# A change to a kernel

A Trainium2 kernel in Tile for eight cores. Each change is traced through the code before it is run; then its result is given, and at the end why.

## The inputs

From the reference program:

~~~python
kernel_name = 'mk_flamingo_gated_d1_seqx_r8_05314f'
~~~

The reference program's inputs, by name, type and shape, before any split over the cores:

~~~text
x: bfloat16 [8, 56, 128]
ctx_1024: bfloat16 [8, 1500, 128]
g_xattn: bfloat16 [1]
g_ffn: bfloat16 [1]
L0_xattn_w_q: bfloat16 [128, 1024]
L0_xattn_w_k: bfloat16 [128, 1024]
L0_xattn_w_v: bfloat16 [128, 1024]
L0_xattn_w_o: bfloat16 [1024, 128]
L0_ffn_router_w: bfloat16 [128, 14]
L0_ffn_rms_w: bfloat16 [14, 128]
L0_ffn_w1: bfloat16 [14, 128, 256]
L0_ffn_w2: bfloat16 [14, 256, 128]
L0_ffn_rms_w_s: bfloat16 [2, 128]
L0_ffn_w1_s: bfloat16 [2, 128, 256]
L0_ffn_w2_s: bfloat16 [2, 256, 128]
~~~

## The kernel

This version passes the check below.

~~~python
import concourse.bass as bass
import concourse.tile as tile
from concourse import mybir
F32 = mybir.dt.float32
BF16 = mybir.dt.bfloat16
ACT = mybir.ActivationFunctionType
ALU = mybir.AluOpType
AX = mybir.AxisListType
ET = mybir.EngineType
T = 56
D = 128
E_R = 14
E_S = 2
EPS_LN = 1e-5
EPS_RMS = 1.1920929e-07
EPS_GATE = 1e-9
def input_shard_spec():
    core = ("core_a", "core_b", "hbm")
    return {"x": (core, None, None), "ctx_1024": (core, None, None)}
def kernel(tc, ins, outs):
    nc = tc.nc
    with nc.allow_low_precision(reason="bf16 operands of matmuls"):
        with tc.sbuf_pool(name="sb", bufs=1) as sb, tc.psum_pool(name="ps", bufs=1) as ps:
            with tc.manual_schedule(engines={ET.PE, ET.Activation, ET.DVE, ET.SP}):
                _body(tc, nc, ins, outs[0], sb, ps)
def _body(tc, nc, ins, out, sb, ps):
    def st(shape, dt, name):
        return sb.tile(shape, dt, name=name)
    V, S, G, PE = nc.vector, nc.scalar, nc.gpsimd, nc.tensor
    x = st([T, D], BF16, "x")
    ctx = st([D, D], BF16, "ctx")
    wq = [st([D, 512], BF16, f"wq{c}") for c in range(2)]
    wk = [st([D, 512], BF16, f"wk{c}") for c in range(2)]
    wv = st([D, 1024], BF16, "wv")
    wo = st([D, 4, 2, D], BF16, "wo")
    w1 = st([D, 16, 256], BF16, "w1")
    w2 = st([D, 16, 256], BF16, "w2")
    rw = st([D, E_R], BF16, "rw")
    W1, W2 = ins["L0_ffn_w1"], ins["L0_ffn_w2"]
    W1S, W2S = ins["L0_ffn_w1_s"], ins["L0_ffn_w2_s"]
    nc.sync.dma_start(out=x[:], in_=ins["x"][0, :, :])
    nc.sync.dma_start(out=ctx[:], in_=ins["ctx_1024"][0, 0:D, :])
    for c in range(2):
        cs = slice(512 * c, 512 * c + 512)
        nc.sync.dma_start(out=wk[c][:], in_=ins["L0_xattn_w_k"][:, cs])
        nc.sync.dma_start(out=wq[c][:], in_=ins["L0_xattn_w_q"][:, cs])
    nc.sync.dma_start(out=wv[:], in_=ins["L0_xattn_w_v"][:, :])
    nc.sync.dma_start(out=wo[:], in_=ins["L0_xattn_w_o"][:, :].rearrange("(c p t) d -> p c t d", p=D, t=2))
    nc.sync.dma_start(out=rw[:], in_=ins["L0_ffn_router_w"][:, :])
    nc.sync.dma_start(out=w1[:, 0:2], in_=W1S[:, :, :].rearrange("e d f -> d e f"))
    for a in (0, 7):
        nc.sync.dma_start(out=w1[:, 2 + a:9 + a], in_=W1[a:a + 7, :, :].rearrange("e d f -> d e f"))
    nc.sync.dma_start(out=w2[:, 0:2], in_=W2S[:, :, :].rearrange("e (p c) d -> p e (c d)", c=2))
    for a in (0, 7):
        nc.sync.dma_start(out=w2[:, 2 + a:9 + a], in_=W2[a:a + 7, :, :].rearrange("e (p c) d -> p e (c d)", c=2))
    S.preload_act_table_set("natural_log_exp_and_others")
    identf = st([D, D], F32, "identf")
    mask = st([D, 2, 64], BF16, "mask")
    rmsw = st([16, D], BF16, "rmsw")
    gb = st([D, 2], BF16, "gb")
    V.memset(mask[:].rearrange("p a b -> p (a b)").bitcast(F32), 0.0)
    with tc.manual_schedule(engines={ET.Pool}):
        G.memset(identf[:], 0.0)
        G.affine_select(out=identf[:], in_=identf[:], compare_op=ALU.not_equal, fill=1.0,
                        base=0, pattern=[[-1, D]], channel_multiplier=1)
        G.affine_select(out=mask[:], in_=mask[:], compare_op=ALU.is_ge, fill=-100.0,
                        base=0, pattern=[[0, 2], [-1, 64]], channel_multiplier=1)
        G.dma_start(out=gb[:, 0:1], in_=ins["g_xattn"][:].unsqueeze(0).to_broadcast([D, 1]))
        G.dma_start(out=gb[:, 1:2], in_=ins["g_ffn"][:].unsqueeze(0).to_broadcast([D, 1]))
        G.dma_start(out=rmsw[0:2, :], in_=ins["L0_ffn_rms_w_s"][:, :])
        G.dma_start(out=rmsw[2:16, :], in_=ins["L0_ffn_rms_w"][:, :])
    warm = st([D, D], BF16, "warm")
    V.memset(warm[:].bitcast(F32), 0.0)
    def keep_warm(dst, n):
        for _ in range(n):
            PE.matmul(dst[:], warm[:], warm[:], start=True, stop=True)
    cst = st([T, 4], F32, "cst")
    e12 = EPS_LN * EPS_RMS / (1.0 + EPS_RMS)
    for j, v in enumerate((EPS_LN, e12, -0.5)):
        V.memset(cst[:, j:j + 1], v)
    eps1, eps12, mhalf = cst[:, 0:1], cst[:, 1:2], cst[:, 2:3]
    bones = st([D, 2], BF16, "bones")
    V.memset(bones[:], 0.0)
    V.memset(bones[0:64, 0:1], 1.0)
    V.memset(bones[64:128, 1:2], 1.0)
    kz = [st([D, 4, T], BF16, f"k{c}") for c in range(2)]
    vt = st([D, 4, 2, 64], BF16, "vt")
    i100 = st([D, 2, 64], BF16, "i100")
    i2 = st([D, T], BF16, "i2")
    r1 = st([D, 1], BF16, "r1")
    rb_ = st([D, 1], BF16, "r2b")
    xc = st([D, D], BF16, "xc")
    xc2 = st([D, D], BF16, "xc2")
    xct = st([D, D], BF16, "xct")
    me = st([D, E_R], BF16, "me")
    for t in (xc, r1, rb_, xc2, xct, me):
        V.memset(t[:], 0.0)
    ident = st([D, D], BF16, "ident")
    V.memset(vt[:, :, :, T:64], 0.0)
    i56f = identf[0:T, 0:T]
    i56 = ident[0:T, 0:T]
    i8 = st([D, T], BF16, "i8")
    V.tensor_scalar(i100[:], identf[:, None, 0:64].to_broadcast([D, 2, 64]), 100.0, None, ALU.mult)
    V.tensor_copy(ident[:], identf[:])
    V.tensor_scalar(i8[:], identf[:, 0:T], 0.125, None, ALU.mult)
    V.tensor_tensor(i2[:], identf[:, 0:T], identf[:, 64:64 + T], ALU.add)
    def stats(src, name):
        s6 = st([T, 6], F32, name + "6")
        mv = st([T, 2], F32, name + "mv")
        V.bn_stats(s6[:], src)
        V.bn_aggr(mv[:], s6[:])
        return mv
    def rsqrt(r, var, eps, name):
        l = st([T, 1], F32, name + "l")
        S.activation(l[:], var, ACT.Ln, bias=eps)
        S.activation(r, l[:], ACT.Exp, scale=-0.5)
    def mtile(shape, dt, name, bufs=2):
        return ps.tile(shape, dt, name=name, tag="m", bufs=bufs)
    sA = [ps.tile([D, 4, T], F32, name=f"s{c}", tag="s", bufs=2) for c in range(2)]
    sT = [ps.tile([D, 4, T], F32, name=f"st{c}", tag="t", bufs=2) for c in range(2)]
    def mask_s(c):
        PE.matmul(sA[c][:], i100[:].rearrange("p a b -> p (a b)"), mask[:, 0:1, 0:T].to_broadcast([D, 4, T]),
                  start=True, stop=False)
    def mask_t(c):
        PE.matmul(sT[c][:], mask[:].rearrange("q a k -> q (a k)"),
                  i100[:, 0:1, 0:T].to_broadcast([D, 4, T]), start=True, stop=False)
    mv1 = stats(x[:], "s1")
    V.tensor_scalar(xc[0:T], x[:], mv1[:, 0:1], None, ALU.subtract)
    fl0 = ps.tile([D, D], F32, name="fl0", tag="p", bufs=2)
    keep_warm(fl0, 9)
    mask_s(0)
    keep_warm(fl0, 4)
    ctp = mtile([D, T], F32, "ctp")
    PE.matmul(ctp[:], ctx[:], ident[:, 0:T], start=True, stop=True)
    rsqrt(r1[0:T], mv1[:, 1:2], eps1, "r1")
    ct = st([D, T], BF16, "ct")
    V.tensor_copy(ct[:], ctp[:])
    keep_warm(fl0, 3)
    xtp = mtile([D, T], F32, "xtp")
    PE.matmul(xtp[:], xc[:], ident[:, 0:T], start=True, stop=True)
    xt = st([D, T], BF16, "xt")
    V.tensor_copy(xt[:], xtp[:])
    mask_t(0)
    rbs = st([D, T], F32, "rbs")
    q = [st([D, 4, T], BF16, f"q{c}") for c in range(2)]
    def proj_k(c):
        kp = ps.tile([D, 4, T], F32, name=f"kp{c}", tag="p", bufs=2)
        for p in range(4):
            PE.matmul(kp[:, p, :], wk[c][:, p * D:(p + 1) * D], ct[:], start=True, stop=True)
        S.copy(kz[c][:], kp[:])
    def proj_q(c):
        qp = ps.tile([D, 4, T], F32, name=f"qp{c}", tag="p", bufs=2)
        for p in range(4):
            PE.matmul(qp[:, p, :], wq[c][:, p * D:(p + 1) * D], xt[:], start=True, stop=True)
        V.tensor_tensor(q[c][:], qp[:], rbs[:, None, :].to_broadcast([D, 4, T]), ALU.mult)
    lo_hi = (slice(0, 64), slice(64, 128))
    rows = (slice(0, T), slice(64, 64 + T))
    def scores(c):
        for p in range(4):
            for a in range(2):
                PE.matmul(sA[c][rows[a], p, :], q[c][lo_hi[a], p, :], kz[c][lo_hi[a], p, :],
                          start=False, stop=(p == 3))
    def scores_t(c):
        for p in range(4):
            for a in range(2):
                PE.matmul(sT[c][rows[a], p, :], kz[c][lo_hi[a], p, :], q[c][lo_hi[a], p, :],
                          start=False, stop=False)
    nm, e, pn = [None] * 2, [None] * 2, [None] * 2
    def negmax(c):
        nm[c] = st([D, 4], BF16, f"nm{c}")
        V.tensor_reduce(nm[c][:], sA[c][:], axis=AX.X, op=ALU.max, negate=True)
    def add_max(c):
        for p in range(4):
            for a in range(2):
                PE.matmul(sT[c][rows[a], p, :], nm[c][rows[a], p:p + 1].to_broadcast([T, T]), i2[rows[a], :],
                          start=False, stop=(p == 3))
    def expo(c):
        e[c] = st([D, 4, T], BF16, f"e{c}")
        S.activation(e[c][:], sT[c][:], ACT.Exp)
    def norm1(c):
        z = mtile([T, 8], F32, f"z{c}")
        for j in range(4):
            PE.matmul(z[:, 2 * j:2 * j + 2], e[c][:, j, :], bones[:], start=True, stop=True)
        r = st([T, 8], BF16, f"r{c}")
        V.reciprocal(r[:], z[:])
        return r
    def norm2(c, r):
        rb = ps.tile([D, 4, T], F32, name=f"rb{c}", tag="s", bufs=2)
        for a in range(2):
            for p in range(4):
                PE.matmul(rb[64 * a:64 * a + 64, p, :], r[:, 2 * p + a:2 * p + a + 1].to_broadcast([T, 64]), i56,
                          start=True, stop=True)
        pn[c] = st([D, 4, T], BF16, f"pn{c}")
        V.tensor_tensor(pn[c][:], e[c][:], rb[:], ALU.mult)
    proj_k(0)
    rbp = mtile([D, T], F32, "rbp")
    PE.matmul(rbp[:], r1[:].to_broadcast([D, D]), i8[:], start=True, stop=True)
    V.tensor_copy(rbs[:], rbp[:])
    flm = mtile([D, D], F32, "flm")
    keep_warm(flm, 1)
    proj_q(0)
    mask_s(1)
    keep_warm(flm, 1)
    mask_t(1)
    proj_k(1)
    proj_q(1)
    scores(0)
    negmax(0)
    scores_t(0)
    vp = ps.tile([D, 4, 2, T], F32, name="vp", tag="p", bufs=2)
    for c in range(4):
        for t in range(2):
            PE.matmul(vp[:, c, t, :], wv[:, 2 * D * c + t:2 * D * (c + 1):2], ct[:], start=True, stop=True)
    S.copy(vt[:, :, :, 0:T], vp[:])
    scores(1)
    negmax(1)
    add_max(0)
    expo(0)
    scores_t(1)
    u = [st([D, 4, D], BF16, f"u{k}") for k in range(2)]
    ups = [ps.tile([D, 4, D], F32, name=f"up{k}", tag="p", bufs=2) for k in range(2)]
    def make_u(cs):
        for c in cs:
            for t in range(2):
                for g in range(4):
                    r32 = slice(32 * g, 32 * g + 32)
                    PE.matmul(ups[g // 2][lo_hi[g % 2], c, :], vt[r32, c, t, :], wo[r32, c, t, :],
                              start=(t == 0), stop=(t == 1), tile_position=(32 * g, 64 * (g % 2)))
    make_u((0, 1))
    add_max(1)
    rr0 = norm1(0)
    expo(1)
    make_u((2, 3))
    for k in range(2):
        S.copy(u[k][:], ups[k][:])
    rr1 = norm1(1)
    norm2(0, rr0)
    norm2(1, rr1)
    rtp = mtile([D, 16], BF16, "rtp")
    PE.transpose(rtp[:], rmsw[:], ident[0:16, 0:16])
    rt = st([D, 16], BF16, "rt")
    S.copy(rt[:], rtp[:])
    rwx = st([D, 16, T], BF16, "rwx")
    G.tensor_copy(rwx[:], rt[:].unsqueeze(2).to_broadcast([D, 16, T]))
    fl3 = ps.tile([D, D], F32, name="fl3", tag="t", bufs=2)
    keep_warm(fl3, 2)
    tg = st([D, 2], F32, "tg")
    eg = st([D, 2], F32, "eg")
    S.activation(eg[:], gb[:], ACT.Exp, scale=2.0)
    V.tensor_scalar(eg[:], eg[:], 1.0, None, ALU.add)
    V.reciprocal(eg[:], eg[:])
    V.tensor_scalar(tg[:], eg[:], -2.0, 1.0, ALU.mult, ALU.add)
    o = ps.tile([T, D], F32, name="o", tag="s", bufs=2)
    for i, p in enumerate((0, 2, 1, 3, 4, 6, 5, 7)):
        PE.matmul(o[:], pn[p // 4][:, p % 4, :], u[p % 2][:, p // 2, :], start=(i == 0), stop=(i == 7))
    x2 = st([T, D], F32, "x2")
    V.scalar_tensor_tensor(x2[:], o[:], tg[0:T, 0:1], x[:], ALU.mult, ALU.add)
    fl4 = ps.tile([D, D], F32, name="fl4", tag="s", bufs=2)
    keep_warm(fl4, 16)
    mv2 = stats(x2[:], "s2")
    V.tensor_scalar(xc2[0:T], x2[:], mv2[:, 0:1], None, ALU.subtract)
    seen = st([D, 1], BF16, "seen")
    V.tensor_copy(seen[:], rwx[:, 0, 0:1])
    rsqrt(rb_[0:T], mv2[:, 1:2], eps12, "r2")
    S.preload_act_table_set("silu_and_others")
    htp = mtile([D, T], F32, "htp")
    PE.matmul(htp[:], xc2[:], ident[:, 0:T], start=True, stop=True)
    va = st([T, 1], F32, "va")
    ra_ = st([T, 1], F32, "r2a")
    G.tensor_tensor(va[:], mv2[:, 1:2], eps1, ALU.add)
    G.tensor_tensor(ra_[:], va[:], mhalf, ALU.pow)
    V.tensor_copy(xct[:, 0:T], htp[:])
    rbp2 = mtile([D, T], F32, "rbp2")
    PE.matmul(rbp2[:], rb_[:].to_broadcast([D, D]), ident[:, 0:T], start=True, stop=True)
    lp = mtile([D, E_R], F32, "lp")
    PE.matmul(lp[:], xct[:], rw[:], start=True, stop=True)
    ys = st([D, 16, T], BF16, "ys")
    ht = st([D, T], BF16, "ht")
    def scale_y(i):
        V.tensor_tensor(ys[:, 4 * i:4 * i + 4, :], ht[:, None, :].to_broadcast([D, 4, T]),
                        rwx[:, 4 * i:4 * i + 4, :], ALU.mult)
    keep_warm(fl4, 6)
    m8 = st([T, 8], F32, "m8")
    mid = st([T, 1], F32, "mid")
    dl = st([T, E_R], F32, "dl")
    sel = st([T, E_R], F32, "sel")
    uu = st([T, E_R], F32, "uu")
    th = st([T, E_R], F32, "th")
    V.tensor_tensor(ht[:], xct[:, 0:T], rbp2[:], ALU.mult)
    V.max(m8[:], lp[0:T])
    scale_y(0)
    V.tensor_scalar(mid[:], m8[:, 0:1], m8[:, 1:2], -0.5, ALU.add, ALU.mult)
    scale_y(1)
    lgm = st([T, E_R], F32, "lgm")
    V.tensor_scalar(lgm[:], lp[0:T], mid[:], ra_[:], ALU.add, ALU.mult)
    V.tensor_scalar(sel[:], lp[0:T], m8[:, 1:2], None, ALU.is_ge)
    S.activation(uu[:], lgm[:], ACT.Tanh)
    V.scalar_tensor_tensor(me[0:T], uu[:], 1.0, sel[:], ALU.add, ALU.mult)
    scale_y(2)
    V.tensor_scalar(dl[:], lp[0:T], m8[:, 0:1], ra_[:], ALU.subtract, ALU.mult)
    scale_y(3)
    hps, hs, hg = [], [], []
    def ffn1(i):
        hp = ps.tile([D, 4, 2, T], F32, name=f"hp{i}", tag="p" if i < 2 else "t", bufs=2)
        for j in range(4):
            for c in range(2):
                PE.matmul(hp[:, j, c, :], w1[:, 4 * i + j, c::2], ys[:, 4 * i + j, :], start=True, stop=True)
        hps.append(hp)
    gs3 = st([D, 4, T], BF16, "gs3")
    gbc = []
    def gates(lo, hi, tag):
        g = ps.tile([D, hi - lo, T], F32, name=f"g{lo}", tag=tag, bufs=2)
        for ex_ in range(lo, hi):
            PE.matmul(g[:, ex_ - lo, :], me[:, ex_ - 2:ex_ - 1].to_broadcast([D, D]), ident[:, 0:T],
                      start=True, stop=True)
        gbc.append(g)
    def silu(i):
        s = st([D, 4, 2, T], BF16, f"hs{i}")
        S.activation(s[:], hps[i][:], ACT.Silu)
        hs.append(s)
    ffn1(0)
    ffn1(1)
    gates(2, 8, "s")
    gates(8, 12, "s")
    ffn1(2)
    ffn1(3)
    silu(0)
    gates(12, 16, "p")
    S.activation(th[:], dl[:], ACT.Tanh, scale=0.5)
    silu(1)
    silu(2)
    S.copy(gs3[:], gbc[2][:])
    silu(3)
    osh = mtile([T, D], F32, "osh")
    for ex_ in range(2):
        for c in range(2):
            PE.matmul(osh[:], hs[0][:, ex_, c, :], w2[:, ex_, c * D:(c + 1) * D],
                      start=(ex_ + c == 0), stop=(ex_ + c == 2))
    dn = st([T, E_R], F32, "dn")
    ex = st([T, E_R], F32, "ex")
    junk = st([T, E_R], F32, "junk")
    zz = st([T, 2], F32, "zz")
    rd = st([T, 1], F32, "rd")
    rn = st([T, 1], F32, "rn")
    xs = st([T, D], F32, "xs")
    def gate(i):
        lo = 2 if i == 0 else 0
        g = st([D, 4, 2, T], BF16, f"hg{i}")
        gsrc = (gbc[0][:, 0:2, :], gbc[0][:, 2:6, :], gbc[1][:], gs3[:])[i]
        V.tensor_tensor(g[:, lo:], hs[i][:, lo:],
                        gsrc.unsqueeze(2).to_broadcast([D, 4 - lo, 2, T]), ALU.mult)
        hg.append(g)
    V.tensor_scalar(dn[:], th[:], -1.0, 1.0, ALU.mult, ALU.add)
    gate(0)
    V.reciprocal(dn[:], dn[:])
    gate(1)
    V.scalar_tensor_tensor(ex[:], th[:], 1.0, dn[:], ALU.add, ALU.mult, accum_out=zz[:, 0:1])
    gate(2)
    V.scalar_tensor_tensor(junk[:], ex[:], 1.0, sel[:], ALU.mult, ALU.mult, accum_out=zz[:, 1:2])
    gate(3)
    V.tensor_scalar(rd[:], zz[:, 0:1], EPS_GATE, zz[:, 1:2], ALU.mult, ALU.add)
    V.tensor_scalar(rn[:], zz[:, 1:2], tg[0:T, 1:2], 0.5, ALU.mult, ALU.mult)
    V.reciprocal(rd[:], rd[:])
    V.scalar_tensor_tensor(xs[:], osh[:], tg[0:T, 1:2], x2[:], ALU.mult, ALU.add)
    V.tensor_scalar(rd[:], rd[:], rn[:], None, ALU.mult)
    oro = mtile([T, D], F32, "oro")
    for ex_ in range(2, 16):
        for c in range(2):
            PE.matmul(oro[:], hg[ex_ // 4][:, ex_ % 4, c, :], w2[:, ex_, c * D:(c + 1) * D],
                      start=(ex_ == 2 and c == 0), stop=(ex_ == 15 and c == 1))
    mine = st([T, D], BF16, "mine")
    V.scalar_tensor_tensor(mine[:], oro[:], rd[:], xs[:], ALU.mult, ALU.add)
    every = st([T // 2, 8, 2, D], BF16, "every")
    with tc.collective(replica_groups=[list(range(8))], shared_outs=[every[:]], sems=1) as cc:
        (recv,) = cc.sems
        inc = 0
        for c in range(2):
            inc += cc.remote_dma_broadcast_einops(every[:, :, c, :], mine[c::2, :], remote_sem=recv,
                                                  repeat="R p f -> S p R f")
        cc.wait_inc(recv, inc, acquire=[every[:]])
    nc.sync.dma_start(out=out[:, :, :].rearrange("r (p c) f -> p r (c f)", c=2),
                      in_=every[:].rearrange("p r c f -> p r (c f)"))
~~~

## The check

Each version is built for the chip and then run in the instruction-level simulator with its race detector on. The run must end, and the outputs must be finite and agree with the reference within bounds. A version can fail by a data race, a semaphore race, a deadlock, NaN or inf, wrong values, a read of memory that it has not written, or a refusal by the build. The simulator fills memory that was never written with NaN and refuses most reads of bytes that still belong to an earlier tile. Tile gives a tile its slot at its first write; tiles of one tag take their slots in the order in which the code first writes them, while other ready work may be reordered; a deadlock over slots is found when the kernel is built. The race detector takes semaphore waits and drains, with what follows from them, as order. Queue order serves between TensorE's matmuls and transposes, except in the row-tile case below; on another engine it does not order a compute instruction's write after an earlier compute instruction's read, whatever the distance. It also counts as data races, when nothing orders them, two engines on one PSUM bank and 32-partition quadrant, reads included; two matmuls from different row tiles of one tiling mode into one bank and quadrant; and two Pool instructions in which different Q7 cores both read or both write the same 16 partitions, the cores being counted from each operand's start partition. A wait on an engine's compute instruction covers its earlier compute instructions. Most reads of SBUF or PSUM bytes last written under another tensor's name are refused, padding included.

## Change 1, to the kernel above

~~~diff
--- before.py
+++ after.py
@@ -58,6 +58,8 @@
     mask = st([D, 2, 64], BF16, "mask")
     rmsw = st([16, D], BF16, "rmsw")
     gb = st([D, 2], BF16, "gb")
+    xd = st([D, D], BF16, "xd")
+    hs = [st([D, 4, 2, 64], BF16, f"hs{i}") for i in range(4)]
     V.memset(mask[:].rearrange("p a b -> p (a b)").bitcast(F32), 0.0)
     with tc.manual_schedule(engines={ET.Pool}):
         G.memset(identf[:], 0.0)
@@ -69,12 +71,17 @@
         G.dma_start(out=gb[:, 1:2], in_=ins["g_ffn"][:].unsqueeze(0).to_broadcast([D, 1]))
         G.dma_start(out=rmsw[0:2, :], in_=ins["L0_ffn_rms_w_s"][:, :])
         G.dma_start(out=rmsw[2:16, :], in_=ins["L0_ffn_rms_w"][:, :])
+        G.memset(xd[:], 0.0)
+        for a in (0, 64):
+            G.dma_start(out=xd[a:a + T, :], in_=ins["x"][0, :, :])
+        for t in hs:
+            G.memset(t[:, :, :, T:64], 0.0)
     warm = st([D, D], BF16, "warm")
     V.memset(warm[:].bitcast(F32), 0.0)
     def keep_warm(dst, n):
         for _ in range(n):
             PE.matmul(dst[:], warm[:], warm[:], start=True, stop=True)
-    cst = st([T, 4], F32, "cst")
+    cst = st([D, 4], F32, "cst")
     e12 = EPS_LN * EPS_RMS / (1.0 + EPS_RMS)
     for j, v in enumerate((EPS_LN, e12, -0.5)):
         V.memset(cst[:, j:j + 1], v)
@@ -91,10 +98,13 @@
     rb_ = st([D, 1], BF16, "r2b")
     xc = st([D, D], BF16, "xc")
     xc2 = st([D, D], BF16, "xc2")
-    xct = st([D, D], BF16, "xct")
-    me = st([D, E_R], BF16, "me")
-    for t in (xc, r1, rb_, xc2, xct, me):
+    xcp = st([D, 192], BF16, "xcp")
+    xct = xcp[:, 64:64 + T]
+    pn = [st([D, 4, 64], BF16, f"pn{c}") for c in range(2)]
+    for t in (xc, r1, rb_, xc2, xcp):
         V.memset(t[:], 0.0)
+    for t in pn:
+        V.memset(t[:, :, T:64], 0.0)
     ident = st([D, D], BF16, "ident")
     V.memset(vt[:, :, :, T:64], 0.0)
     i56f = identf[0:T, 0:T]
@@ -105,8 +115,9 @@
     V.tensor_scalar(i8[:], identf[:, 0:T], 0.125, None, ALU.mult)
     V.tensor_tensor(i2[:], identf[:, 0:T], identf[:, 64:64 + T], ALU.add)
     def stats(src, name):
-        s6 = st([T, 6], F32, name + "6")
-        mv = st([T, 2], F32, name + "mv")
+        n = src.shape[0]
+        s6 = st([n, 6], F32, name + "6")
+        mv = st([n, 2], F32, name + "mv")
         V.bn_stats(s6[:], src)
         V.bn_aggr(mv[:], s6[:])
         return mv
@@ -132,7 +143,7 @@
     keep_warm(fl0, 4)
     ctp = mtile([D, T], F32, "ctp")
     PE.matmul(ctp[:], ctx[:], ident[:, 0:T], start=True, stop=True)
-    rsqrt(r1[0:T], mv1[:, 1:2], eps1, "r1")
+    rsqrt(r1[0:T], mv1[:, 1:2], eps1[0:T], "r1")
     ct = st([D, T], BF16, "ct")
     V.tensor_copy(ct[:], ctp[:])
     keep_warm(fl0, 3)
@@ -165,7 +176,7 @@
             for a in range(2):
                 PE.matmul(sT[c][rows[a], p, :], kz[c][lo_hi[a], p, :], q[c][lo_hi[a], p, :],
                           start=False, stop=False)
-    nm, e, pn = [None] * 2, [None] * 2, [None] * 2
+    nm, e = [None] * 2, [None] * 2
     def negmax(c):
         nm[c] = st([D, 4], BF16, f"nm{c}")
         V.tensor_reduce(nm[c][:], sA[c][:], axis=AX.X, op=ALU.max, negate=True)
@@ -190,8 +201,7 @@
             for p in range(4):
                 PE.matmul(rb[64 * a:64 * a + 64, p, :], r[:, 2 * p + a:2 * p + a + 1].to_broadcast([T, 64]), i56,
                           start=True, stop=True)
-        pn[c] = st([D, 4, T], BF16, f"pn{c}")
-        V.tensor_tensor(pn[c][:], e[c][:], rb[:], ALU.mult)
+        V.tensor_tensor(pn[c][:, :, 0:T], e[c][:], rb[:], ALU.mult)
     proj_k(0)
     rbp = mtile([D, T], F32, "rbp")
     PE.matmul(rbp[:], r1[:].to_broadcast([D, D]), i8[:], start=True, stop=True)
@@ -250,126 +260,130 @@
     V.tensor_scalar(eg[:], eg[:], 1.0, None, ALU.add)
     V.reciprocal(eg[:], eg[:])
     V.tensor_scalar(tg[:], eg[:], -2.0, 1.0, ALU.mult, ALU.add)
-    o = ps.tile([T, D], F32, name="o", tag="s", bufs=2)
+    o = ps.tile([D, D], F32, name="o", tag="s", bufs=2)
     for i, p in enumerate((0, 2, 1, 3, 4, 6, 5, 7)):
-        PE.matmul(o[:], pn[p // 4][:, p % 4, :], u[p % 2][:, p // 2, :], start=(i == 0), stop=(i == 7))
-    x2 = st([T, D], F32, "x2")
-    V.scalar_tensor_tensor(x2[:], o[:], tg[0:T, 0:1], x[:], ALU.mult, ALU.add)
+        for a in range(2):
+            PE.matmul(o[lo_hi[a], :], pn[p // 4][:, p % 4, :], u[p % 2][:, p // 2, :], start=(i == 0), stop=(i == 7))
+    x2 = st([D, D], F32, "x2")
+    rws = st([D, 7, 2], BF16, "rws")
+    for j in range(2):
+        V.tensor_copy(rws[:, :, 1 - j], rw[:].rearrange("p (a b) -> p a b", b=2)[:, :, j])
+    V.scalar_tensor_tensor(x2[:], o[:], tg[:, 0:1], xd[:], ALU.mult, ALU.add)
     fl4 = ps.tile([D, D], F32, name="fl4", tag="s", bufs=2)
     keep_warm(fl4, 16)
     mv2 = stats(x2[:], "s2")
-    V.tensor_scalar(xc2[0:T], x2[:], mv2[:, 0:1], None, ALU.subtract)
+    V.tensor_scalar(xc2[0:T], x2[0:T], mv2[0:T, 0:1], None, ALU.subtract)
     seen = st([D, 1], BF16, "seen")
     V.tensor_copy(seen[:], rwx[:, 0, 0:1])
-    rsqrt(rb_[0:T], mv2[:, 1:2], eps12, "r2")
+    rsqrt(rb_[0:T], mv2[0:T, 1:2], eps12[0:T], "r2")
     S.preload_act_table_set("silu_and_others")
     htp = mtile([D, T], F32, "htp")
     PE.matmul(htp[:], xc2[:], ident[:, 0:T], start=True, stop=True)
-    va = st([T, 1], F32, "va")
-    ra_ = st([T, 1], F32, "r2a")
+    va = st([D, 1], F32, "va")
+    ra_ = st([D, 1], F32, "r2a")
     G.tensor_tensor(va[:], mv2[:, 1:2], eps1, ALU.add)
     G.tensor_tensor(ra_[:], va[:], mhalf, ALU.pow)
-    V.tensor_copy(xct[:, 0:T], htp[:])
+    V.tensor_copy(xct, htp[:])
     rbp2 = mtile([D, T], F32, "rbp2")
     PE.matmul(rbp2[:], rb_[:].to_broadcast([D, D]), ident[:, 0:T], start=True, stop=True)
     lp = mtile([D, E_R], F32, "lp")
-    PE.matmul(lp[:], xct[:], rw[:], start=True, stop=True)
+    PE.matmul(lp[:], xcp[:, 64:192], rw[:], start=True, stop=False)
+    PE.matmul(lp[:], xcp[:, 0:128], rws[:].rearrange("p a b -> p (a b)"), start=False, stop=True)
     ys = st([D, 16, T], BF16, "ys")
     ht = st([D, T], BF16, "ht")
     def scale_y(i):
         V.tensor_tensor(ys[:, 4 * i:4 * i + 4, :], ht[:, None, :].to_broadcast([D, 4, T]),
                         rwx[:, 4 * i:4 * i + 4, :], ALU.mult)
     keep_warm(fl4, 6)
-    m8 = st([T, 8], F32, "m8")
-    mid = st([T, 1], F32, "mid")
-    dl = st([T, E_R], F32, "dl")
-    sel = st([T, E_R], F32, "sel")
-    uu = st([T, E_R], F32, "uu")
-    th = st([T, E_R], F32, "th")
-    V.tensor_tensor(ht[:], xct[:, 0:T], rbp2[:], ALU.mult)
-    V.max(m8[:], lp[0:T])
-    scale_y(0)
-    V.tensor_scalar(mid[:], m8[:, 0:1], m8[:, 1:2], -0.5, ALU.add, ALU.mult)
-    scale_y(1)
-    lgm = st([T, E_R], F32, "lgm")
-    V.tensor_scalar(lgm[:], lp[0:T], mid[:], ra_[:], ALU.add, ALU.mult)
-    V.tensor_scalar(sel[:], lp[0:T], m8[:, 1:2], None, ALU.is_ge)
-    S.activation(uu[:], lgm[:], ACT.Tanh)
-    V.scalar_tensor_tensor(me[0:T], uu[:], 1.0, sel[:], ALU.add, ALU.mult)
-    scale_y(2)
-    V.tensor_scalar(dl[:], lp[0:T], m8[:, 0:1], ra_[:], ALU.subtract, ALU.mult)
-    scale_y(3)
-    hps, hs, hg = [], [], []
+    m8 = st([D, 8], F32, "m8")
+    mid = st([D, 1], F32, "mid")
+    dl = st([D, E_R], F32, "dl")
+    sel = st([D, E_R], F32, "sel")
+    uu = st([D, E_R], F32, "uu")
+    th = st([D, E_R], F32, "th")
+    me = st([D, E_R], F32, "me")
+    lgm = st([D, E_R], F32, "lgm")
+    dn = st([D, E_R], F32, "dn")
+    ex = st([D, E_R], F32, "ex")
+    junk = st([D, E_R], F32, "junk")
+    zz = st([D, 2], F32, "zz")
+    rd = st([D, 1], F32, "rd")
+    rn = st([D, 1], F32, "rn")
+    xs = st([T, D], F32, "xs")
+    hps = []
     def ffn1(i):
         hp = ps.tile([D, 4, 2, T], F32, name=f"hp{i}", tag="p" if i < 2 else "t", bufs=2)
         for j in range(4):
             for c in range(2):
                 PE.matmul(hp[:, j, c, :], w1[:, 4 * i + j, c::2], ys[:, 4 * i + j, :], start=True, stop=True)
         hps.append(hp)
-    gs3 = st([D, 4, T], BF16, "gs3")
-    gbc = []
-    def gates(lo, hi, tag):
-        g = ps.tile([D, hi - lo, T], F32, name=f"g{lo}", tag=tag, bufs=2)
-        for ex_ in range(lo, hi):
-            PE.matmul(g[:, ex_ - lo, :], me[:, ex_ - 2:ex_ - 1].to_broadcast([D, D]), ident[:, 0:T],
-                      start=True, stop=True)
-        gbc.append(g)
     def silu(i):
-        s = st([D, 4, 2, T], BF16, f"hs{i}")
-        S.activation(s[:], hps[i][:], ACT.Silu)
-        hs.append(s)
-    ffn1(0)
-    ffn1(1)
-    gates(2, 8, "s")
-    gates(8, 12, "s")
-    ffn1(2)
-    ffn1(3)
+        S.activation(hs[i][:, :, :, 0:T], hps[i][:], ACT.Silu)
+    def slot(dst, k):
+        for c in range(2):
+            for a in range(2):
+                ex_ = 2 * k + a
+                PE.matmul(dst[lo_hi[a], :], hs[ex_ // 4][:, ex_ % 4, c, :], w2[:, ex_, c * D:(c + 1) * D],
+                          start=(c == 0), stop=(c == 1))
+    oro = mtile([T, D], F32, "oro")
+    def add_slot(src, k):
+        PE.matmul(oro[:], i2[:], src, start=(k == 1), stop=(k == 7))
+    pr = [st([D, 2, D], BF16, f"pr{i}") for i in range(4)]
+    V.tensor_tensor(ht[:], xct, rbp2[:], ALU.mult)
+    scale_y(0)
+    V.max(m8[:], lp[:])
+    scale_y(1)
+    V.tensor_scalar(mid[:], m8[:, 0:1], m8[:, 1:2], -0.5, ALU.add, ALU.mult)
+    scale_y(2)
+    V.tensor_scalar(lgm[:], lp[:], mid[:], ra_[:], ALU.add, ALU.mult)
+    scale_y(3)
+    V.tensor_scalar(sel[:], lp[:], m8[:, 1:2], None, ALU.is_ge)
+    V.tensor_scalar(dl[:], lp[:], m8[:, 0:1], ra_[:], ALU.subtract, ALU.mult)
+    for i in range(4):
+        ffn1(i)
     silu(0)
-    gates(12, 16, "p")
+    S.activation(uu[:], lgm[:], ACT.Tanh)
+    silu(1)
     S.activation(th[:], dl[:], ACT.Tanh, scale=0.5)
-    silu(1)
     silu(2)
-    S.copy(gs3[:], gbc[2][:])
     silu(3)
-    osh = mtile([T, D], F32, "osh")
+    V.scalar_tensor_tensor(me[:], uu[:], 1.0, sel[:], ALU.add, ALU.mult)
+    y = [ps.tile([D, 2, D], F32, name=f"y{i}", tag="s" if i < 2 else "p", bufs=2) for i in range(4)]
+    ylast = ps.tile([D, D], F32, name="ylast", tag="t", bufs=2)
+    slot(y[0][:, 0, :], 1)
     for ex_ in range(2):
         for c in range(2):
-            PE.matmul(osh[:], hs[0][:, ex_, c, :], w2[:, ex_, c * D:(c + 1) * D],
+            PE.matmul(y[0][0:64, 1, :], hs[0][:, ex_, c, :], w2[:, ex_, c * D:(c + 1) * D],
                       start=(ex_ + c == 0), stop=(ex_ + c == 2))
-    dn = st([T, E_R], F32, "dn")
-    ex = st([T, E_R], F32, "ex")
-    junk = st([T, E_R], F32, "junk")
-    zz = st([T, 2], F32, "zz")
-    rd = st([T, 1], F32, "rd")
-    rn = st([T, 1], F32, "rn")
-    xs = st([T, D], F32, "xs")
-    def gate(i):
-        lo = 2 if i == 0 else 0
-        g = st([D, 4, 2, T], BF16, f"hg{i}")
-        gsrc = (gbc[0][:, 0:2, :], gbc[0][:, 2:6, :], gbc[1][:], gs3[:])[i]
-        V.tensor_tensor(g[:, lo:], hs[i][:, lo:],
-                        gsrc.unsqueeze(2).to_broadcast([D, 4 - lo, 2, T]), ALU.mult)
-        hg.append(g)
+    def gate(dst, src, k, n):
+        V.tensor_tensor(dst, src, me[:, 2 * k - 2:2 * (k + n - 1) - 1:2].unsqueeze(2).to_broadcast([D, n, D]), ALU.mult)
+    gate(pr[0][:, 0:1, :], y[0][:, 0:1, :], 1, 1)
     V.tensor_scalar(dn[:], th[:], -1.0, 1.0, ALU.mult, ALU.add)
-    gate(0)
+    V.scalar_tensor_tensor(xs[:], y[0][0:T, 1, :], tg[0:T, 1:2], x2[0:T], ALU.mult, ALU.add)
     V.reciprocal(dn[:], dn[:])
-    gate(1)
+    for a in range(2):
+        slot(y[1][:, a, :], 2 + a)
+    gate(pr[1][:], y[1][:], 2, 2)
     V.scalar_tensor_tensor(ex[:], th[:], 1.0, dn[:], ALU.add, ALU.mult, accum_out=zz[:, 0:1])
-    gate(2)
+    add_slot(pr[0][:, 0, :], 1)
+    for a in range(2):
+        slot(y[2][:, a, :], 4 + a)
+    gate(pr[2][:], y[2][:], 4, 2)
     V.scalar_tensor_tensor(junk[:], ex[:], 1.0, sel[:], ALU.mult, ALU.mult, accum_out=zz[:, 1:2])
-    gate(3)
+    for a in range(2):
+        add_slot(pr[1][:, a, :], 2 + a)
+    slot(y[3][:, 0, :], 6)
+    slot(ylast[:], 7)
+    gate(pr[3][:, 0:1, :], y[3][:, 0:1, :], 6, 1)
+    S.activation(pr[3][:, 1, :], ylast[:], ACT.Copy, scale=me[:, 12:13])
+    for k in range(4, 8):
+        add_slot(pr[k // 2][:, k % 2, :], k)
     V.tensor_scalar(rd[:], zz[:, 0:1], EPS_GATE, zz[:, 1:2], ALU.mult, ALU.add)
-    V.tensor_scalar(rn[:], zz[:, 1:2], tg[0:T, 1:2], 0.5, ALU.mult, ALU.mult)
+    V.tensor_scalar(rn[:], zz[:, 1:2], tg[:, 1:2], 0.5, ALU.mult, ALU.mult)
     V.reciprocal(rd[:], rd[:])
-    V.scalar_tensor_tensor(xs[:], osh[:], tg[0:T, 1:2], x2[:], ALU.mult, ALU.add)
     V.tensor_scalar(rd[:], rd[:], rn[:], None, ALU.mult)
-    oro = mtile([T, D], F32, "oro")
-    for ex_ in range(2, 16):
-        for c in range(2):
-            PE.matmul(oro[:], hg[ex_ // 4][:, ex_ % 4, c, :], w2[:, ex_, c * D:(c + 1) * D],
-                      start=(ex_ == 2 and c == 0), stop=(ex_ == 15 and c == 1))
     mine = st([T, D], BF16, "mine")
-    V.scalar_tensor_tensor(mine[:], oro[:], rd[:], xs[:], ALU.mult, ALU.add)
+    V.scalar_tensor_tensor(mine[:], oro[:], rd[0:T], xs[:], ALU.mult, ALU.add)
     every = st([T // 2, 8, 2, D], BF16, "every")
     with tc.collective(replica_groups=[list(range(8))], shared_outs=[every[:]], sems=1) as cc:
         (recv,) = cc.sems
~~~

### Trace

1. Hunks in order.
   - New SBUF `xd`; `hs` allocated early with width 64.
   - Pool memsets `xd`, issues two DMAs into it, and memsets the `hs` pads.
   - `cst` grows to 128 partitions.
   - `xct` becomes a view into `xcp [D,192]`; `pn` is early and zero-padded; the `me` memset goes.
   - `stats` takes its row count from `src`; the `rsqrt` arguments are cut to `0:T`; `norm2` writes `pn[:, :, 0:T]`.
   - `o` and `x2` have 128 rows, the tokens held twice; `rws` is new.
   - `lp` comes from two matmuls; the router tiles have 128 rows.
   - `gates`, `gs3`, `hg` and `osh` go; `y0..y3`, `ylast`, `pr` and `add_slot` come.

2. Who writes `xd`? `G.memset(xd[:], 0.0)`, then DMAs to partitions 0–55 and 64–119. The DMA overwrites memset bytes, and Tile's access tracking puts a wait between these writes to one tile. The two DMAs are disjoint. Rows 56–63 and 120–127 stay zero. Closed.

3. `hs` pads: Pool writes columns 56–63, `silu` writes `hs[i][:, :, :, 0:T]`, and `slot` reads all 64. Both writers are recorded on the same tile, so the matmul has both as dependencies. All Pool operands start at partition 0, so each core keeps its own 16 partitions.

4. `pn`: DVE memsets `t[:, :, T:64]` on both tiles; `norm2` writes 0:56. The `o` matmul takes a [128,64] stationary operand and writes `o[lo_hi[a], :]`.
   - At i=0, a=0 the start clears quadrants 0–1; a=1 clears quadrants 2–3. Later trips accumulate in their own quadrants.
   - Does a=1's start erase a=0's group? The Trainium skill's PSUM page gives the zero region as the bank times the quadrants written, so it does not.
   - Contraction is 128 rows, so there are column tiles only. Rows 56–63 come out as zero.

5. `x2` over 128 rows reads `o`, `tg[:, 0:1]` and `xd`, all written in full. On pad rows x2=0 and the variance is 0. `va` is 1e-5, so `ra_` is about 316, finite. `eps1` and `mhalf` are now 128 rows, filled by `V.memset(cst[:, j:j + 1], v)`. The `rsqrt` calls cut the constants to 56 rows, matching `l`.

6. `lp`: `xcp` holds tokens in columns 64–119 and zeros elsewhere.
   - The first matmul uses columns 64–191: partition m gets column 64+m, so tokens fall on 0–55 with the plain `rw`.
   - The second uses columns 0–127: tokens fall on 64–119 with `rws`, where `rws[:, a, 1-j] = rw[:, 2a+j]` swaps each pair.
   - The first has `start=True` over 128 partitions and 14 columns, so the second adds everywhere. DVE writes `rws` before `x2`, and Tile tracks PE's read of it.

7. Router rows: half 1 has the same multiset of logits, hence the same `m8` and `mid`; the variance is the same too, since `x2` holds the tokens twice. Pad rows: lp=0, `sel`=1, `uu`=0, `me`=1; th=0, dn=1, ex=1, zz=14. `me` is written on all 128 rows, so losing its memset exposes nothing.

8. Expert pairing: slot k puts expert 2k in rows 0–63 and 2k+1 in rows 64–127. The routed numbers are 2k-2 and 2k-1.
   - Column 2k-2 of `me` holds 2k-2 in half 0 and, swapped, 2k-1 in half 1.
   - Slices: k=1,n=1 gives 0:1:2 → {0}; k=2,n=2 gives 2:5:2 → {2,4}; k=4,n=2 gives 6:9:2 → {6,8}; k=6 gives {10}; `ylast` uses `me[:, 12:13]` for k=7. All match.
   - Gating after `w2` equals gating before it, since the gate is per token and expert.

9. Combination: `add_slot` multiplies by `i2`, which is 1 at p=t and p=64+t, so the halves are summed into 56 rows. Pad rows of `pr` are 0×1, finite. k=4..7 read `pr[2][:,0]`, `pr[2][:,1]`, `pr[3][:,0]`, `pr[3][:,1]`, each written. `pr[0][:, 1]` is unwritten and never read. Start is at k=1, stop at k=7.

10. Two groups share the bank of `y[0]`: does the second start damage slot 1? Slot 1's four matmuls finish their accumulation before the shared expert begins, and `first_mm` clears bits, not data. The same holds for `y[1]` and `y[2]`.

11. Could DVE's `gate(pr[0]...)` read `y[0][:, 0:1, :]` while PE writes `y[0][0:64, 1, :]`? They share bank and quadrants. The shared matmuls are traced before the gate, and Tile's dependencies are per bank within a tensor, so the gate waits for them too. `y[1]` and `y[2]` are gated after both slots; `y[3]` holds only slot 6. Slot 7 goes to `ylast`, in another bank, so ACT and DVE do not meet.

12. PSUM slots, two per tag.
   - s: sA0, sA1, rb0, rb1, o, fl4, y0, y1. y0 follows `o`, read for x2; y1 follows fl4, which nobody reads.
   - p ends hp0, hp1, y2, y3, released by silu(0) and silu(1).
   - t: sT0, sT1, fl3, hp2, hp3, ylast; ylast follows hp2, released by silu(2).
   - m ends htp, rbp2, lp, oro; oro follows rbp2, read by `ht`, while lp keeps the other bank.
   - The largest new tile is 2×128×4 = 1024 B, within a bank.

13. Can the fixed queues form a cycle? PE runs ffn1(0..3), whose inputs need only scale_y. ACT runs silu(0), then Tanh on `lgm`, which DVE makes before `me`. DVE waits on `uu`, then on `y[0]`, which needs hs[0]. y2 and y3 need silu(0) and silu(1), y1 nothing newer; add_slot(1) waits on pr[0], whose gate precedes it. DVE's pr[2] gate needs y2, and PE reaches y2 after add_slot(1). Nothing points backward.

14. Operand legality: every gate has one PSUM input and one SBUF input; outputs to SBUF may be bf16. Pool touches only SBUF. `ACT.Copy` with `scale=me[:, 12:13]` is a [128,1] pointer operand, which the ScalarE page of the Trainium skill allows. It calls copy a filler of every table set; Tanh already ran with this set.

15. `xs` reads `y[0][0:T, 1, :]`, `tg[0:T, 1:2]` and `x2[0:T]`; the final line uses `rd[0:T]`. Shapes are 56×128 throughout. The collective part is unchanged.

16. No fault was found. The riskiest new access is DVE's read of slot 1 in the bank where PE writes the shared expert; it is closed by the gate coming after those matmuls in the code, under bank-level tracking. A small doubt remains over the builder's view of the Copy with a pointer scale. The forecast is a pass.

Verdict before the run: it passes the check (chance of passing: 83 in 100).

### Result

The version passed the check.

## Why change 1 passed

A near version read memory that it had not written, or went out of bounds:

~~~text
concourse.bass_interp.WorkerFailure: Worker process crashed during simulation: 1 (exit code 1), 2 (exit code 1), 3 (exit code 1), 4 (exit code 1), 5 (exit code 1), 6 (exit code 1), 7 (exit code 1), 8 (exit code 1)
Worker 1 raised RuntimeError: Attempt to read data for sbuf tensor pr0_509 (id: 88) accessed memory that's uninitialized
(The other workers' errors are in this exception's `raised`, and on stderr.)
~~~

From that version to this one:

~~~diff
--- before.py
+++ after.py
@@ -358,26 +358,25 @@
     def gate(dst, src, k, n):
         V.tensor_tensor(dst, src, me[:, 2 * k - 2:2 * (k + n - 1) - 1:2].unsqueeze(2).to_broadcast([D, n, D]), ALU.mult)
-    for i in (1, 2):
-        for a in range(2):
-            slot(y[i][:, a, :], 2 * i + a)
-        if i == 1:
-            add_slot(pr[0][:, 0, :], 1)
-        else:
-            for a in range(2):
-                add_slot(pr[1][:, a, :], 2 + a)
-    slot(y[3][:, 0, :], 6)
-    slot(ylast[:], 7)
-    for k in range(4, 8):
-        add_slot(pr[k // 2][:, k % 2, :], k)
     gate(pr[0][:, 0:1, :], y[0][:, 0:1, :], 1, 1)
     V.tensor_scalar(dn[:], th[:], -1.0, 1.0, ALU.mult, ALU.add)
     V.scalar_tensor_tensor(xs[:], y[0][0:T, 1, :], tg[0:T, 1:2], x2[0:T], ALU.mult, ALU.add)
     V.reciprocal(dn[:], dn[:])
+    for a in range(2):
+        slot(y[1][:, a, :], 2 + a)
     gate(pr[1][:], y[1][:], 2, 2)
     V.scalar_tensor_tensor(ex[:], th[:], 1.0, dn[:], ALU.add, ALU.mult, accum_out=zz[:, 0:1])
+    add_slot(pr[0][:, 0, :], 1)
+    for a in range(2):
+        slot(y[2][:, a, :], 4 + a)
     gate(pr[2][:], y[2][:], 4, 2)
     V.scalar_tensor_tensor(junk[:], ex[:], 1.0, sel[:], ALU.mult, ALU.mult, accum_out=zz[:, 1:2])
+    for a in range(2):
+        add_slot(pr[1][:, a, :], 2 + a)
+    slot(y[3][:, 0, :], 6)
+    slot(ylast[:], 7)
     gate(pr[3][:, 0:1, :], y[3][:, 0:1, :], 6, 1)
     S.activation(pr[3][:, 1, :], ylast[:], ACT.Copy, scale=me[:, 12:13])
+    for k in range(4, 8):
+        add_slot(pr[k // 2][:, k % 2, :], k)
     V.tensor_scalar(rd[:], zz[:, 0:1], EPS_GATE, zz[:, 1:2], ALU.mult, ALU.add)
     V.tensor_scalar(rn[:], zz[:, 1:2], tg[:, 1:2], 0.5, ALU.mult, ALU.mult)
~~~

The change could most easily have broken in the order between the gated copies and the sums that consume them. `pr` is a list of four new tiles, and `add_slot` feeds them to the PE as the moving operand.

Tile draws a dependency from the accesses already traced, so a read traced before its write gets no edge to it. In this version every write comes first. `gate(pr[0][:, 0:1, :], y[0][:, 0:1, :], 1, 1)` precedes `add_slot(pr[0][:, 0, :], 1)`. `gate(pr[1][:], y[1][:], 2, 2)` precedes the two `add_slot(pr[1][:, a, :], 2 + a)`. The loop `for k in range(4, 8)` follows the gates of `pr[2]` and `pr[3]` and the `ACT.Copy` into `pr[3][:, 1, :]`.

The near version issued all the sums above the first gate. Its message names `pr0_509` as uninitialized, which is the operand of its first sum, `add_slot(pr[0][:, 0, :], 1)`. The lines that differ move the sums below their gates. The `slot` calls move with them, but each stands above the gate or Copy that reads it in both versions. The rule comes from the code's trace order and the message.

The trace in hindsight. The forecast was right. Step 9 decided it, with "each written", but it matched indices only and did not set out that each gate stands above its sum; step 13 mentions that order only for `pr[0]` and as a deadlock question. Step 16 ranks the bank shared by slot 1 and the shared expert as riskiest, while the near version failed on `pr`.

Recounted, step 12's tags s, p, t and m hold as written. Step 7's 14 ones give zz=14, which holds. Step 13 is incomplete: it gives only the bank releases for `y[2]` and `y[3]`. Their slots also read `hs[2]` and `hs[3]`, so they wait for `silu(2)` and `silu(3)`, and `y[1]` reads `hs[1]`, so it waits for `silu(1)`. All of these stand above the Copy on ACT, so its conclusion that nothing points backward holds.

The result settles step 16's doubt that the build might refuse the Copy with a pointer scale, and the queue order of step 13. The chip itself is not run.

To carry over. When a change moves work into new tiles in Tile code, check for each tile that the writing line stands above every reading line in the order traced, since an earlier read gets no dependency on a later write.
